# Pairwise bilinear embedding interactions with dense features and a three-layer MLP

A Trainium2 kernel in raw Bass, and a series of changes to it. Each change is traced through the code, then its result is given.

The kernel handles four batches of 512 rows; the first is unrolled and the other three run in a loop on every engine. GpSimd gathers embedding rows for ten chunks of up to four fields. TensorE transposes each chunk into `t_ps`, ScalarE and VectorE split it into a rounded part and a remainder in `parts`, and the sync engine stacks both through `scratch` into one of two `e4` slots. In 105 steps TensorE multiplies `w4` units by `e4`, VectorE multiplies the result by `eT`, and TensorE sums it into `z_ps`, while the MLP of the batch before runs in between. Semaphores with counts per batch order everything: each engine runs its own list in program order and waits for the counts of the others.

## The inputs

The reference program's inputs, by name, type and shape:

~~~text
dense_ctx: float32 [2048, 16]
ids: int32 [2048, 39]
tbl_0: float32 [1000, 32]
tbl_1: float32 [125000, 32]
tbl_2: float32 [12500, 32]
tbl_3: float32 [12500, 32]
tbl_4: float32 [1000, 32]
tbl_5: float32 [1250, 32]
tbl_6: float32 [1000, 32]
tbl_7: float32 [1000, 32]
tbl_8: float32 [12500, 32]
tbl_9: float32 [1000, 32]
tbl_10: float32 [1000, 32]
tbl_11: float32 [1000, 32]
tbl_12: float32 [1250, 32]
tbl_13: float32 [125000, 32]
tbl_14: float32 [1000, 32]
tbl_15: float32 [1000, 32]
tbl_16: float32 [125000, 32]
tbl_17: float32 [1250, 32]
tbl_18: float32 [125000, 32]
tbl_19: float32 [1250, 32]
tbl_20: float32 [1250, 32]
tbl_21: float32 [125000, 32]
tbl_22: float32 [125000, 32]
tbl_23: float32 [12500, 32]
tbl_24: float32 [1000, 32]
tbl_25: float32 [12500, 32]
tbl_26: float32 [1000, 32]
tbl_27: float32 [125000, 32]
tbl_28: float32 [1250, 32]
tbl_29: float32 [1000, 32]
tbl_30: float32 [1000, 32]
tbl_31: float32 [1000, 32]
tbl_32: float32 [1250, 32]
tbl_33: float32 [1000, 32]
tbl_34: float32 [1250, 32]
tbl_35: float32 [1250, 32]
tbl_36: float32 [1250, 32]
tbl_37: float32 [1000, 32]
tbl_38: float32 [12500, 32]
W_top1: float32 [757, 512]
b_top1: float32 [512]
W_top2: float32 [512, 256]
b_top2: float32 [256]
W_top3: float32 [256, 1]
L0_rec_w: float32 [32, 741, 32]
~~~

## The kernel

This version passes the check below.

~~~python
import numpy as np
import concourse.bass as bass
from concourse import mybir
from contextlib import ExitStack
P = 128
F = 39
D = 32
B = 2048
NB = 512
NT = B // NB
TPG = NB // P
C = P // D
NG = -(-F // C)
DENSE = 16
H1, H2 = 512, 256
PAIRS = F * (F - 1) // 2
def fields_in(g):
    return min(C, F - C * g)
def plan():
    units, steps, first_step = [], [], []
    for g in range(NG):
        first_step.append(len(steps))
        start = len(units)
        for gi in range(g + 1):
            js = range(C * g, C * g + fields_in(g))
            for j in js if gi < g else reversed(js):
                if C * gi < j:
                    units.append((g, gi, j))
        for u in range(start, len(units), 2):
            steps.append(list(range(u, min(u + 2, len(units)))))
    first_step.append(len(steps))
    return units, steps, first_step
UNITS, STEPS, FIRST_STEP = plan()
NU, NS = len(UNITS), len(STEPS)
STEP_OF = {u: n for n, us in enumerate(STEPS) for u in us}
UPT = P // C
NZ = -(-(PAIRS + DENSE) // P)
def place_sums():
    free = [(t, v % 4, C * (v // 4)) for t in range(NZ) for v in range(UPT)
            if not (t == NZ - 1 and v % 4 == 0 and C * (v // 4) < DENSE)]
    places, behind_two, behind_three = [], None, None
    for g, gi, j in UNITS:
        n = min(C, j - C * gi)
        if n == 1 and behind_three:
            place, behind_three = behind_three, None
        elif n == 2 and behind_two and behind_two[0] == free[0][0]:
            place, behind_two = behind_two, None
        else:
            place = free.pop(0)
            tile, quad, row = place
            if n == 2:
                behind_two = (tile, quad, row + 2)
            if n == 3 or (n == 2 and fields_in(g) < C):
                behind_three = (tile, quad, row + 3)
                behind_two = behind_two if n == 3 else None
        places.append(place)
    return places
PLACES = place_sums()
WP = 8
NP = NU // WP
SELW = 2 * D - 1
R = 5
assert NU % WP == 0 and NG % R == 0 and NG % 2 == 0
SPLIT_LAG = 1
BRING = {}
for g in range(2, NG):
    BRING.setdefault(max(FIRST_STEP[g - 1], FIRST_STEP[g] - 8), g)
def at(t, per_group, n):
    return per_group * t + n
MLP = ([(1, m, k) for m in range(H1 // P) for k in range(NZ)]
       + [(2, m, k) for m in range(H2 // P) for k in range(H1 // P)]
       + [(3, 0, k) for k in range(H2 // P)])
LAYER_INPUTS = {1: NZ, 2: H1 // P, 3: H2 // P}
ITEM = {(1, m): m for m in range(H1 // P)} | {(2, m): H1 // P + m for m in range(H2 // P)} | {(3, 0): H1 // P + H2 // P}
NI = len(ITEM)
def mlp_pieces(batch):
    done = batch * 3 // 2
    return MLP[done:(batch + 1) * 3 // 2]
def last_step_with(gi):
    return max(STEP_OF[u] for u in range(NU) if UNITS[u][1] == gi)
def last_step_of_tile(tile):
    return max(STEP_OF[u] for u in range(NU) if PLACES[u][0] == tile)
def pieces_for(g):
    def needed(x):
        return -(-(STEPS[FIRST_STEP[x + 1] - 1][-1] + 1) // WP) if x >= 0 else 0
    return range(needed(g - 1), needed(g))
def tower(nc, tables, ids, dense, w, w1, b1, w2, b2, w3, sel_in, ident_in, y):
    F32, F32R, I32 = mybir.dt.float32, mybir.dt.float32r, mybir.dt.int32
    ALU, ACT = mybir.AluOpType, mybir.ActivationFunctionType
    IDX_A = 5 * C
    with ExitStack() as ctx:
        def sb(name, shape, dt=F32):
            return ctx.enter_context(nc.sbuf_tensor(name, shape, dt))
        def sem(name):
            return ctx.enter_context(nc.semaphore(name))
        w4 = sb("w4", [P, NU, P], F32R)
        e_rows = sb("e_rows", [P, R, TPG, P])
        eT = sb("eT", [P, NG, NB])
        parts = sb("parts", [P, 2, NB], F32R)
        e4 = sb("e4", [P, 2, C, NB], F32R)
        prod = sb("prod", [P, 4, 2, NB])
        zT = sb("zT", [P, NZ, NB])
        h1 = sb("h1", [P, H1 // P, NB])
        w1s = sb("w1s", [P, NZ, H1])
        w2s = sb("w2s", [P, H1 // P, H2])
        w3s = sb("w3s", [P, H2 // P])
        b1s = sb("b1s", [P, H1 // P])
        b2s = sb("b2s", [P, H2 // P])
        sel = sb("sel", [P, SELW])
        ident = sb("ident", [P, P])
        dense_g = sb("dense_g", [P, TPG, DENSE])
        idx_a = sb("idx_a", [P, IDX_A * TPG], I32)
        idx_b = sb("idx_b", [P, (F - IDX_A) * TPG], I32)
        stage = h1[:, :, :].rearrange("p m n -> p (m n)").rearrange("p (s n) -> p s n", s=2)
        h2 = zT[:, NZ - H2 // P:NZ, :]
        y_sb = h1[0:1, 0, :]
        scratch = nc.dram_tensor("scratch", (2, C, 2, D, NB), F32, kind="Internal").ap()
        u_ps = ctx.enter_context(nc.psum_tensor("u_ps", [P, 2, 2, NB], F32))
        z_ps = ctx.enter_context(nc.psum_tensor("z_ps", [P, 2, NB], F32))
        t_ps = ctx.enter_context(nc.psum_tensor("t_ps", [P, NB], F32))
        m_ps = ctx.enter_context(nc.psum_tensor("m_ps", [P, NB], F32))
        s_const = sem("s_const")
        s_mlpw = sem("s_mlpw")
        s_idxa = sem("s_idxa")
        s_idxb = sem("s_idxb")
        s_dense = sem("s_dense")
        s_rows = [sem(f"s_rows{r}") for r in range(R)]
        s_tp = sem("s_tp")
        s_eh = sem("s_eh")
        s_et = sem("s_et")
        s_el = sem("s_el")
        s_scr = sem("s_scr")
        s_e4 = [sem("s_e40"), sem("s_e41")]
        s_stage = [sem("s_stage0"), sem("s_stage1")]
        s_wh = sem("s_wh")
        s_wl = sem("s_wl")
        s_held = sem("s_held")
        s_pad = sem("s_pad")
        s_u = sem("s_u")
        s_mul = sem("s_mul")
        s_red = sem("s_red")
        s_z = sem("s_z")
        s_zc = sem("s_zc")
        s_m = sem("s_m")
        s_mc = sem("s_mc")
        s_y = sem("s_y")
        ROWS = 16 * TPG
        E4 = 16 * 2
        E4_GROUP = E4 * NG // 2
        def rows_count(g):
            return ROWS * sum(fields_in(x) for x in range(g % R, g + 1, R))
        def rows_group(g):
            return rows_count(NG - R + g % R)
        def e4_count(g):
            return E4 * (g // 2 + 1)
        def hold(eng):
            eng.sem_inc(s_held, 1)
        block = ctx.enter_context(nc.Block())
        @block.gpsimd
        def _(pool):
            def group(t, first):
                for g in range(NG):
                    if g == 0:
                        pool.wait_ge(s_idxa, at(t, 16, 16))
                        hold(pool)
                    if C * g == IDX_A:
                        pool.wait_ge(s_idxb, at(t, 16, 16))
                        hold(pool)
                    if not first or g >= R:
                        pool.wait_ge(s_tp, at(t, NG, g - R + 1))
                        hold(pool)
                    for q in range(fields_in(g)):
                        f = C * g + q
                        idx, col = (idx_a, f * TPG) if f < IDX_A else (idx_b, (f - IDX_A) * TPG)
                        for n in range(TPG):
                            pool.indirect_dma_start(
                                e_rows[:, g % R, n, D * q:D * q + D], None, tables[f],
                                bass.IndirectOffsetOnAxis(ap=idx[:, col + n:col + n + 1], axis=0),
                            ).then_inc(s_rows[g % R], 16)
            group(0, True)
            with pool.Fori(1, NT) as t:
                group(t, False)
        @block.sync
        def _(sp):
            def load_piece(k):
                if k >= NP:
                    return
                if k >= 2:
                    sp.wait_ge(s_wl, k - 1)
                for r in range(4):
                    sp.dma_start(stage[D * r:D * r + D, k % 2, :],
                                 w[:, k * WP * P:(k + 1) * WP * P]).then_inc(s_stage[k % 2], 16)
            def stack_chunk(t, g, first):
                nj = fields_in(g)
                here = scratch[g % 2, 0:nj]
                if not first or g >= 2:
                    sp.wait_ge(s_e4[g % 2], at(t, E4_GROUP, e4_count(g) - E4))
                    hold(sp)
                sp.wait_ge(s_eh, at(t, NG, g + 1))
                hold(sp)
                sp.dma_start(here[:, 0], parts[0:D * nj, 0, :].bitcast(F32)).then_inc(s_scr, 16)
                sp.wait_ge(s_el, at(t, NG, g + 1))
                hold(sp)
                sp.dma_start(here[:, 1], parts[0:D * nj, 1, :].bitcast(F32)).then_inc(s_scr, 16)
                if not first or g >= 2:
                    sp.wait_ge(s_u, at(t, NS, FIRST_STEP[g - 1] if g >= 2 else FIRST_STEP[NG - 1 + g] - NS))
                    hold(sp)
                sp.wait_ge(s_scr, at(t, 32 * NG, 32 * (g + 1)))
                hold(sp)
                for r in range(2):
                    sp.dma_start(e4[2 * D * r:2 * D * (r + 1), g % 2, 0:nj, :].bitcast(F32),
                                 here.rearrange("j h a n -> (h a) j n")).then_inc(s_e4[g % 2], 16)
            def group(t, first):
                if not first:
                    sp.wait_ge(s_z, at(t, 1, 0))
                    hold(sp)
                    sp.wait_ge(s_tp, at(t, NG, 0))
                    hold(sp)
                dense_rows = dense[0:1] if first else dense[bass.ds(t, 1)]
                idx_rows = ids[0:1] if first else ids[bass.ds(t, 1)]
                next_rows = ids[1:2] if first else ids[bass.ds(t + 1, 1)]
                sp.dma_start(idx_b[:, :], idx_rows[:, :, IDX_A * TPG:].rearrange("t p n -> p (t n)")).then_inc(s_idxb, 16)
                sp.dma_start(dense_g[:, :, :], dense_rows.rearrange("t p n d -> p (t n) d")).then_inc(s_dense, 16)
                for g in range(NG):
                    if first:
                        for k in pieces_for(g):
                            load_piece(k + 2)
                    stack_chunk(t, g, first)
                    if C * (g + 1) == IDX_A:
                        sp.dma_start(idx_a[:, :], next_rows[:, :, 0:IDX_A * TPG].rearrange("t p n -> p (t n)")).then_inc(s_idxa, 16)
            sp.dma_start(idx_a[:, :], ids[0, :, 0:IDX_A * TPG]).then_inc(s_idxa, 16)
            sp.dma_start(ident[:, :], ident_in).then_inc(s_const, 16)
            load_piece(0)
            sp.dma_start(sel[:, :], sel_in).then_inc(s_const, 16)
            load_piece(1)
            group(0, True)
            with sp.Fori(1, NT) as t:
                group(t, False)
            sp.wait_ge(s_idxa, 16 * (NT + 1))
        @block.tensor
        def _(pe):
            def transpose_chunk(t, g, first):
                pe.wait_ge(s_rows[g % R], at(t, rows_group(g), rows_count(g)))
                if not first or g >= 1:
                    pe.wait_ge(s_et, at(t, NG, g))
                n = D * fields_in(g)
                for b in range(TPG):
                    last = nc.tensor.transpose(t_ps[0:n, b * P:b * P + P], e_rows[:, g % R, b, 0:n], ident[:, :])
                last.then_inc(s_tp, 1)
            def interact(t, n, first):
                g = UNITS[STEPS[n][0]][0]
                if n in FIRST_STEP:
                    pe.wait_ge(s_e4[g % 2], at(t, E4_GROUP, e4_count(g)))
                    if first:
                        pe.wait_ge(s_wl, max(pieces_for(g), default=0) + 1)
                if n >= 2:
                    pe.wait_ge(s_mul, at(t, NS, n - 1))
                for i, u in enumerate(STEPS[n]):
                    last = nc.tensor.matmul(u_ps[:, n % 2, i, :], w4[:, u, :], e4[:, g % 2, UNITS[u][2] - C * g, :],
                                            start=True, stop=True)
                last.then_inc(s_u, 1)
            def reduce(t, batch, first):
                pe.wait_ge(s_mul, at(t, NS, batch[-1] + 1))
                for n in batch:
                    for i, u in enumerate(STEPS[n]):
                        tile, quad, row = PLACES[u]
                        opens = (tile, quad) not in [x[:2] for x in PLACES[:u]]
                        closes = (tile, quad) not in [x[:2] for x in PLACES[u + 1:]] and (tile, quad) != (NZ - 1, 0)
                        if tile >= 2 and tile not in [x[0] for x in PLACES[:u]]:
                            pe.wait_ge(s_zc, at(t, NZ, tile - 1))
                        last = nc.tensor.matmul(z_ps[D * quad:D * quad + D, tile % 2, :],
                                                sel[:, D - 1 - row:2 * D - 1 - row], prod[:, n % 4, i, :],
                                                start=opens, stop=closes, skip_group_check=True)
                    last.then_inc(s_red, 1)
            def add_dense(t):
                pe.wait_ge(s_dense, at(t, 16, 16))
                for b in range(TPG):
                    last = nc.tensor.matmul(z_ps[0:DENSE, (NZ - 1) % 2, b * P:b * P + P], dense_g[:, b, :],
                                            ident[:, :], start=False, stop=b == TPG - 1, skip_group_check=True)
                last.then_inc(s_z, 1)
            def mlp_piece(t, layer, m, k):
                if (layer, m, k) == (1, 0, 0):
                    pe.wait_ge(s_mlpw, 16 * 5)
                    pe.wait_ge(s_zc, at(t, NZ, NZ))
                elif k == 0:
                    pe.wait_ge(s_mc, at(t, NI, ITEM[layer, m]))
                stop = k == LAYER_INPUTS[layer] - 1
                if layer == 1:
                    last = nc.tensor.matmul(m_ps[:, :], w1s[:, k, m * P:m * P + P], zT[:, k, :], start=k == 0, stop=stop)
                elif layer == 2:
                    last = nc.tensor.matmul(m_ps[:, :], w2s[:, k, m * P:m * P + P], h1[:, k, :], start=k == 0, stop=stop)
                else:
                    last = nc.tensor.matmul(m_ps[0:1, :], w3s[:, k:k + 1], h2[:, k, :], start=k == 0, stop=stop)
                if stop:
                    last.then_inc(s_m, 1)
            def group(t, first):
                transpose_chunk(t, 0, first)
                transpose_chunk(t, 1, first)
                for n in range(0, NS + 2, 2):
                    for x in range(n, min(n + 2, NS)):
                        if x in BRING:
                            transpose_chunk(t, BRING[x], first)
                        interact(t, x, first)
                    if not first:
                        for piece in mlp_pieces(n // 2):
                            mlp_piece(t - 1, *piece)
                    if n >= 2:
                        reduce(t, range(n - 2, min(n, NS)), first)
                add_dense(t)
            pe.wait_ge(s_const, 32)
            group(0, True)
            with pe.Fori(1, NT) as t:
                group(t, False)
            for piece in MLP:
                mlp_piece(NT - 1, *piece)
        @block.scalar
        def _(act):
            def take_chunk(t, g, first):
                n = D * fields_in(g)
                if not first or g >= 1:
                    act.wait_ge(s_scr, at(t, 32 * NG, 32 * g))
                act.wait_ge(s_tp, at(t, NG, g + 1))
                nc.scalar.copy(parts[0:n, 0, :], t_ps[0:n, :]).then_inc(s_eh, 1)
                if not first:
                    act.wait_ge(s_mul, at(t, NS, last_step_with(g) + 1 - NS))
                nc.scalar.copy(eT[0:n, g, :], t_ps[0:n, :]).then_inc(s_et, 1)
            def weights_high(k):
                act.wait_ge(s_stage[k % 2], 64 * (k // 2 + 1))
                nc.scalar.copy(w4[:, k * WP:(k + 1) * WP, :].rearrange("p u n -> p (u n)"),
                               stage[:, k % 2, :]).then_inc(s_wh, 1)
            def take_z(t, tile, first):
                if tile < NZ - 1:
                    act.wait_ge(s_red, at(t, NS, last_step_of_tile(tile) + 1))
                else:
                    act.wait_ge(s_z, at(t, 1, 1))
                if not first and tile == 0:
                    act.wait_ge(s_m, at(t - 1, NI, H1 // P))
                nc.scalar.copy(zT[:, tile, :], z_ps[:, tile % 2, :]).then_inc(s_zc, 1)
            def take_mlp(t, layer, m, dst):
                act.wait_ge(s_m, at(t, NI, ITEM[layer, m] + 1))
                if layer == 1:
                    nc.scalar.activation(h1[:, m, :], m_ps[:, :], ACT.Relu, bias=b1s[:, m:m + 1]).then_inc(s_mc, 1)
                elif layer == 2:
                    nc.scalar.activation(h2[:, m, :], m_ps[:, :], ACT.Relu, bias=b2s[:, m:m + 1]).then_inc(s_mc, 1)
                else:
                    nc.scalar.copy(y_sb, m_ps[0:1, :]).then_inc(s_mc, 1)
                    act.wait_ge(s_mc, at(t, NI, NI))
                    act.sem_inc(s_held, 1)
                    act.dma_start(dst, y_sb).then_inc(s_y, 16)
            def group(t, first):
                if first:
                    for k in pieces_for(0):
                        weights_high(k)
                take_chunk(t, 0, first)
                if first:
                    for k in pieces_for(1):
                        weights_high(k)
                take_chunk(t, 1, first)
                for n in range(0, NS + 2, 2):
                    for x in (n, n + 1):
                        if x in BRING:
                            if first:
                                for k in pieces_for(BRING[x]):
                                    weights_high(k)
                            take_chunk(t, BRING[x], first)
                    if not first:
                        for layer, m, k in mlp_pieces(n // 2):
                            if k == LAYER_INPUTS[layer] - 1:
                                take_mlp(t - 1, layer, m, y[bass.ds(t - 1, 1), :])
                    for tile in range(NZ - 1):
                        if last_step_of_tile(tile) in (n - 2, n - 1):
                            take_z(t, tile, first)
                take_z(t, NZ - 1, first)
                if not first:
                    act.wait_ge(s_y, at(t, 16, 0))
            for dst, src in ((w1s[:, :, :], w1), (w2s[:, :, :], w2), (w3s[:, :], w3), (b1s[:, :], b1), (b2s[:, :], b2)):
                act.dma_start(dst, src).then_inc(s_mlpw, 16)
            group(0, True)
            act.wait_ge(s_mlpw, 16 * 5)
            with act.Fori(1, NT) as t:
                group(t, False)
            for layer, m in ITEM:
                take_mlp(NT - 1, layer, m, y[NT - 1:NT, :])
            act.wait_ge(s_y, 16 * NT)
        @block.vector
        def _(dve):
            def split_chunk(t, g, first):
                n = D * fields_in(g)
                dve.wait_ge(s_et, at(t, NG, g + 1))
                nc.vector.tensor_tensor(parts[0:n, 1, :], eT[0:n, g, :], parts[0:n, 0, :].bitcast(F32),
                                        ALU.subtract).then_inc(s_el, 1)
            def weights_low(k):
                dve.wait_ge(s_wh, k + 1)
                piece = w4[P // 2:P, k * WP:(k + 1) * WP, :].rearrange("p u n -> p (u n)")
                nc.vector.tensor_tensor(piece, stage[P // 2:P, k % 2, :], piece.bitcast(F32),
                                        ALU.subtract).then_inc(s_wl, 1)
            def multiply(t, n, first):
                dve.wait_ge(s_u, at(t, NS, n + 1))
                if n >= 4:
                    dve.wait_ge(s_red, at(t, NS, n - 3))
                elif n == 0 and not first:
                    dve.wait_ge(s_red, at(t, NS, 0))
                k = len(STEPS[n])
                gi = [UNITS[u][1] for u in STEPS[n]]
                e = eT[:, gi[0]:gi[-1] + 1, :]
                if k == 2 and gi[0] == gi[1]:
                    e = e.broadcast_to([P, 2, NB])
                nc.vector.tensor_tensor(prod[:, n % 4, 0:k, :], u_ps[:, n % 2, 0:k, :], e,
                                        ALU.mult).then_inc(s_mul, 1)
            def group(t, first):
                for g in (0, 1):
                    if first:
                        for k in pieces_for(g):
                            weights_low(k)
                    split_chunk(t, g, first)
                for n in range(NS):
                    if n - SPLIT_LAG in BRING:
                        g = BRING[n - SPLIT_LAG]
                        if first:
                            for k in pieces_for(g):
                                weights_low(k)
                        split_chunk(t, g, first)
                    multiply(t, n, first)
            nc.vector.memset(eT[D * fields_in(NG - 1):P, NG - 1, :], 0.0).then_inc(s_pad, 1)
            dve.wait_ge(s_pad, 1)
            group(0, True)
            with dve.Fori(1, NT) as t:
                group(t, False)
def kernel(**inputs):
    import numpy as _np
    import concourse.bacc as _bacc
    from concourse import mybir as _mybir
    from concourse.bass_utils import run_bass_kernel_spmd as _run
    nc = _bacc.Bacc("TRN2", target_bir_lowering=False, num_devices=1)
    arrays = {}
    def give(name, a):
        a = _np.ascontiguousarray(a)
        arrays[f"in_{name}_dram"] = a
        return nc.dram_tensor(f"in_{name}_dram", a.shape, _mybir.dt.from_np(a.dtype), kind="ExternalInput").ap()
    tables = [give(f"tbl_{f}", inputs[f"tbl_{f}"]) for f in range(F)]
    ids = _np.asarray(inputs["ids"])
    by_group = ids.reshape(NT, TPG, P, F).transpose(0, 2, 3, 1).reshape(NT, P, F * TPG)
    ids_in = give("ids", _np.concatenate([by_group, _np.zeros_like(by_group[:1])]))
    dense = _np.asarray(inputs["dense_ctx"]).reshape(NT, TPG, P, DENSE).transpose(0, 2, 1, 3)
    dense_in = give("dense", dense)
    w = _np.asarray(inputs["L0_rec_w"])
    w1 = _np.asarray(inputs["W_top1"])
    w_units = _np.zeros((D, NU, C, D), w.dtype)
    w1_rows = _np.zeros((NZ * P, H1), w1.dtype)
    for u, (g, gi, j) in enumerate(UNITS):
        tile, quad, row = PLACES[u]
        for q in range(min(C, j - C * gi)):
            i = C * gi + q
            pair = i * F - i * (i + 1) // 2 + j - i - 1
            w_units[:, u, q, :] = w[:, pair, :]
            w1_rows[tile * P + D * quad + row + q] = w1[pair]
    w1_rows[(NZ - 1) * P:(NZ - 1) * P + DENSE] = w1[PAIRS:]
    w_in = give("w", w_units.reshape(D, NU * P))
    w1_in = give("w1", w1_rows.reshape(NZ, P, H1).transpose(1, 0, 2))
    w2_in = give("w2", _np.asarray(inputs["W_top2"]).reshape(H1 // P, P, H2).transpose(1, 0, 2))
    w3_in = give("w3", _np.asarray(inputs["W_top3"]).reshape(H2 // P, P).T)
    b1_in = give("b1", _np.asarray(inputs["b_top1"]).reshape(H1 // P, P).T)
    b2_in = give("b2", _np.asarray(inputs["b_top2"]).reshape(H2 // P, P).T)
    sel = _np.zeros((P, SELW), _np.float32)
    for p in range(P):
        sel[p, D - 1 + p // D] = 1.0
    sel_in = give("sel", sel)
    ident_in = give("ident", _np.eye(P, dtype=_np.float32))
    y = nc.dram_tensor("out_y_dram", (NT, NB), _mybir.dt.float32, kind="ExternalOutput").ap()
    tower(nc, tables, ids_in, dense_in, w_in, w1_in, b1_in, w2_in, b2_in, w3_in, sel_in, ident_in, y)
    r = _run(nc, [arrays], core_ids=[0])
    return r.results[0]["out_y_dram"].reshape(B, 1)
~~~

## The check

Each version is built for the chip and then run in the instruction-level simulator with its race detector on. The run must end, and the outputs must be finite and agree with the reference within bounds. A version can fail by a data race (a PSUM bank conflict among them), a semaphore race, a deadlock, NaN or inf, wrong values, a read of memory that it has not written, or a refusal by the build. The simulator fills memory that was never written with NaN and refuses most reads of bytes that still belong to an earlier tile.

## Change 1, to the kernel above

~~~diff
--- before.py
+++ after.py
@@ -61,10 +61,15 @@
 SELW = 2 * D - 1
 R = 5
 assert NU % WP == 0 and NG % R == 0 and NG % 2 == 0
-SPLIT_LAG = 1
-BRING = {}
-for g in range(2, NG):
-    BRING.setdefault(max(FIRST_STEP[g - 1], FIRST_STEP[g] - 8), g)
+LEAD = 8
+SPLIT_LAG = 0
+def bring(steps_ahead, chunks_ahead):
+    places = {}
+    for g in range(2, NG):
+        places.setdefault(max(FIRST_STEP[max(g - chunks_ahead, 1)], FIRST_STEP[g] - steps_ahead), []).append(g)
+    return places
+BRING_FIRST = bring(4, 1)
+BRING = bring(LEAD, 2)
 def at(t, per_group, n):
     return per_group * t + n
 MLP = ([(1, m, k) for m in range(H1 // P) for k in range(NZ)]
@@ -96,7 +101,7 @@
         w4 = sb("w4", [P, NU, P], F32R)
         e_rows = sb("e_rows", [P, R, TPG, P])
         eT = sb("eT", [P, NG, NB])
-        parts = sb("parts", [P, 2, NB], F32R)
+        parts = sb("parts", [P, 2, 2, NB], F32R)
         e4 = sb("e4", [P, 2, C, NB], F32R)
         prod = sb("prod", [P, 4, 2, NB])
         zT = sb("zT", [P, NZ, NB])
@@ -198,10 +203,10 @@
                     hold(sp)
                 sp.wait_ge(s_eh, at(t, NG, g + 1))
                 hold(sp)
-                sp.dma_start(here[:, 0], parts[0:D * nj, 0, :].bitcast(F32)).then_inc(s_scr, 16)
+                sp.dma_start(here[:, 0], parts[0:D * nj, g % 2, 0, :].bitcast(F32)).then_inc(s_scr, 16)
                 sp.wait_ge(s_el, at(t, NG, g + 1))
                 hold(sp)
-                sp.dma_start(here[:, 1], parts[0:D * nj, 1, :].bitcast(F32)).then_inc(s_scr, 16)
+                sp.dma_start(here[:, 1], parts[0:D * nj, g % 2, 1, :].bitcast(F32)).then_inc(s_scr, 16)
                 if not first or g >= 2:
                     sp.wait_ge(s_u, at(t, NS, FIRST_STEP[g - 1] if g >= 2 else FIRST_STEP[NG - 1 + g] - NS))
                     hold(sp)
@@ -298,8 +303,8 @@
                 transpose_chunk(t, 1, first)
                 for n in range(0, NS + 2, 2):
                     for x in range(n, min(n + 2, NS)):
-                        if x in BRING:
-                            transpose_chunk(t, BRING[x], first)
+                        for g in (BRING_FIRST if first else BRING).get(x, ()):
+                            transpose_chunk(t, g, first)
                         interact(t, x, first)
                     if not first:
                         for piece in mlp_pieces(n // 2):
@@ -317,10 +322,10 @@
         def _(act):
             def take_chunk(t, g, first):
                 n = D * fields_in(g)
-                if not first or g >= 1:
-                    act.wait_ge(s_scr, at(t, 32 * NG, 32 * g))
+                if not first or g >= 2:
+                    act.wait_ge(s_scr, at(t, 32 * NG, 32 * (g - 1)))
                 act.wait_ge(s_tp, at(t, NG, g + 1))
-                nc.scalar.copy(parts[0:n, 0, :], t_ps[0:n, :]).then_inc(s_eh, 1)
+                nc.scalar.copy(parts[0:n, g % 2, 0, :], t_ps[0:n, :]).then_inc(s_eh, 1)
                 if not first:
                     act.wait_ge(s_mul, at(t, NS, last_step_with(g) + 1 - NS))
                 nc.scalar.copy(eT[0:n, g, :], t_ps[0:n, :]).then_inc(s_et, 1)
@@ -358,11 +363,11 @@
                 take_chunk(t, 1, first)
                 for n in range(0, NS + 2, 2):
                     for x in (n, n + 1):
-                        if x in BRING:
+                        for g in (BRING_FIRST if first else BRING).get(x, ()):
                             if first:
-                                for k in pieces_for(BRING[x]):
+                                for k in pieces_for(g):
                                     weights_high(k)
-                            take_chunk(t, BRING[x], first)
+                            take_chunk(t, g, first)
                     if not first:
                         for layer, m, k in mlp_pieces(n // 2):
                             if k == LAYER_INPUTS[layer] - 1:
@@ -387,7 +392,7 @@
             def split_chunk(t, g, first):
                 n = D * fields_in(g)
                 dve.wait_ge(s_et, at(t, NG, g + 1))
-                nc.vector.tensor_tensor(parts[0:n, 1, :], eT[0:n, g, :], parts[0:n, 0, :].bitcast(F32),
+                nc.vector.tensor_tensor(parts[0:n, g % 2, 1, :], eT[0:n, g, :], parts[0:n, g % 2, 0, :].bitcast(F32),
                                         ALU.subtract).then_inc(s_el, 1)
             def weights_low(k):
                 dve.wait_ge(s_wh, k + 1)
@@ -414,8 +419,7 @@
                             weights_low(k)
                     split_chunk(t, g, first)
                 for n in range(NS):
-                    if n - SPLIT_LAG in BRING:
-                        g = BRING[n - SPLIT_LAG]
+                    for g in (BRING_FIRST if first else BRING).get(n - SPLIT_LAG, ()):
                         if first:
                             for k in pieces_for(g):
                                 weights_low(k)
~~~

The change double-buffers `parts` by chunk parity, relaxes the `s_scr` wait in `take_chunk` by one chunk, drops the split lag, and gives the first batch its own bring schedule. Two things are to be checked: whether each half of `parts` is rewritten only after its earlier `scratch` copies have landed, and whether the SBUF tensors still fit in a partition with the larger `parts`.

ScalarE's copy in `take_chunk` fills the high half of slot `g % 2`; VectorE's `split_chunk` fills the low half after `s_et`. `stack_chunk` sends both to `scratch`, adding 32 to `s_scr` per chunk, and waits for `32 * (g + 1)` before the next chunk's copies, so counts of two chunks cannot mix. `take_chunk` waits for `32 * (g - 1)`: chunk `g - 2`, the slot's last user, has landed. Its low copy followed `s_el`, so VectorE's read is over too. `NG` is 10, even: in later batches chunk 0 waits for `320 * t - 32`, past the previous chunk 8, and chunk 1 for `320 * t`, past chunk 9.

`parts` grows from 4096 to 8192 bytes per partition. `w4` takes 102400, `eT` 20480, `e4` and `prod` 16384 each, `zT` and `w1s` 12288 each, `e_rows` 10240, `h1` 8192, `w2s` 4096, the small tensors 1676. The total is 212620. The Trainium skill's SBUF page gives 224 KiB less 16 KiB of descriptor scratch, about 208 KiB. Everything fits. The new schedule closes no circle either: in the loop chunk 5 is taken at `n` = 22, ahead of the `take_z` on tile 0 that waits for the fourth layer-1 item, which TensorE ends after step 31, and chunk 6 comes at step 34.

Verdict: it passes the check.

Result: the version passed the check.

## Change 2, on top of change 1

~~~diff
--- before.py
+++ after.py
@@ -61,14 +61,14 @@
 SELW = 2 * D - 1
 R = 5
 assert NU % WP == 0 and NG % R == 0 and NG % 2 == 0
-LEAD = 8
+LEAD = 5
 SPLIT_LAG = 0
 def bring(steps_ahead, chunks_ahead):
     places = {}
     for g in range(2, NG):
         places.setdefault(max(FIRST_STEP[max(g - chunks_ahead, 1)], FIRST_STEP[g] - steps_ahead), []).append(g)
     return places
-BRING_FIRST = bring(4, 1)
+BRING_FIRST = bring(8, 1)
 BRING = bring(LEAD, 2)
 def at(t, per_group, n):
     return per_group * t + n
~~~

The change lowers `LEAD` to 5, so later batches bring most chunks closer to their first use, and makes the first batch bring its chunks up to eight steps ahead. Two things are to be checked: whether the first batch's `weights_high` and `load_piece` waits resolve at the earlier steps, and whether `take_z` on tile 0 gets its `s_m` count without needing a chunk that `take_chunk` handles later.

In the first batch chunks 2 to 9 come at steps 2, 6, 12, 22, 34, 48, 64 and 82, none before `FIRST_STEP[g - 1]`. `weights_high(k)` needs the loads that `sync` issues no later than the gap before `stack_chunk(g)`. The preceding `stack_chunk(g - 1)` needs its own chunk, brought earlier, and steps before `FIRST_STEP[g - 2]`, already past, and `load_piece(k + 2)` needs `weights_low(k)` from the same place. These waits resolve.

In the loop `bring(5, 2)` puts chunk 5 at step 25, so ScalarE takes it at `n` = 24. Tile 0's last unit is in step 20, so `take_z` on it stands at `n` = 22. There it waits for `s_m` at four finished layer-1 items. Piece 23, the last of 24, is in `mlp_pieces(15)`, which TensorE runs after `interact` of step 31.

TensorE stops at step 27: it needs `s_mul` for step 25. VectorE, with `SPLIT_LAG` 0, runs `split_chunk` of chunk 5 before multiplying step 25 and waits for `s_et`. That comes from `take_chunk` of chunk 5, behind ScalarE's `take_z`. The circle is closed with `s_m` one item short.

Verdict: it deadlocks.

Result: the version deadlocked.

~~~text
DeadlockException: Deadlock detected!
simulate(): machine quiescent with 35 timeline(s) still parked — deadlock:
  core 0 I-1463: parked on SemWait { wait: SyncWait { sync_type: semaphore, id: 111, ant_name: Some("s_eh"), wait_mode: sem_ge_reg, wait_value: None, wait_reg: Some("SP_tmp_1460") }, receive_overhead_ns: 0 }
  core 0 I-2512: parked on DeviceAcquire { device: Engine { engine: PE, component: WAIT_STAGE }, role: OTHER, parts: DeviceParts { mask: 65535, mode: 0 } }
  core 0 I-2512: parked on SemWait { wait: SyncWait { sync_type: semaphore, id: 124, ant_name: Some("s_mul"), wait_mode: sem_ge_reg, wait_value: None, wait_reg: Some("PE_tmp_2509") }, receive_overhead_ns: 29 }
  core 0 I-2513: parked on DeviceAcquire { device: Engine { engine: PE, component: WAIT_STAGE }, role: OTHER, parts: DeviceParts { mask: 65535, mode: 0 } }
[cut]
~~~

## Change 3, on top of change 1

~~~diff
--- before.py
+++ after.py
@@ -61,14 +61,14 @@
 SELW = 2 * D - 1
 R = 5
 assert NU % WP == 0 and NG % R == 0 and NG % 2 == 0
-LEAD = 8
-SPLIT_LAG = 0
+LEAD = 12
+SPLIT_LAG = 1
 def bring(steps_ahead, chunks_ahead):
     places = {}
     for g in range(2, NG):
         places.setdefault(max(FIRST_STEP[max(g - chunks_ahead, 1)], FIRST_STEP[g] - steps_ahead), []).append(g)
     return places
-BRING_FIRST = bring(4, 1)
+BRING_FIRST = bring(8, 1)
 BRING = bring(LEAD, 2)
 def at(t, per_group, n):
     return per_group * t + n
@@ -101,7 +101,7 @@
         w4 = sb("w4", [P, NU, P], F32R)
         e_rows = sb("e_rows", [P, R, TPG, P])
         eT = sb("eT", [P, NG, NB])
-        parts = sb("parts", [P, 2, 2, NB], F32R)
+        parts = sb("parts", [P, 2, NB], F32R)
         e4 = sb("e4", [P, 2, C, NB], F32R)
         prod = sb("prod", [P, 4, 2, NB])
         zT = sb("zT", [P, NZ, NB])
@@ -203,10 +203,10 @@
                     hold(sp)
                 sp.wait_ge(s_eh, at(t, NG, g + 1))
                 hold(sp)
-                sp.dma_start(here[:, 0], parts[0:D * nj, g % 2, 0, :].bitcast(F32)).then_inc(s_scr, 16)
+                sp.dma_start(here[:, 0], parts[0:D * nj, 0, :].bitcast(F32)).then_inc(s_scr, 16)
                 sp.wait_ge(s_el, at(t, NG, g + 1))
                 hold(sp)
-                sp.dma_start(here[:, 1], parts[0:D * nj, g % 2, 1, :].bitcast(F32)).then_inc(s_scr, 16)
+                sp.dma_start(here[:, 1], parts[0:D * nj, 1, :].bitcast(F32)).then_inc(s_scr, 16)
                 if not first or g >= 2:
                     sp.wait_ge(s_u, at(t, NS, FIRST_STEP[g - 1] if g >= 2 else FIRST_STEP[NG - 1 + g] - NS))
                     hold(sp)
@@ -322,10 +322,10 @@
         def _(act):
             def take_chunk(t, g, first):
                 n = D * fields_in(g)
-                if not first or g >= 2:
-                    act.wait_ge(s_scr, at(t, 32 * NG, 32 * (g - 1)))
+                if not first or g >= 1:
+                    act.wait_ge(s_scr, at(t, 32 * NG, 32 * g))
                 act.wait_ge(s_tp, at(t, NG, g + 1))
-                nc.scalar.copy(parts[0:n, g % 2, 0, :], t_ps[0:n, :]).then_inc(s_eh, 1)
+                nc.scalar.copy(parts[0:n, 0, :], t_ps[0:n, :]).then_inc(s_eh, 1)
                 if not first:
                     act.wait_ge(s_mul, at(t, NS, last_step_with(g) + 1 - NS))
                 nc.scalar.copy(eT[0:n, g, :], t_ps[0:n, :]).then_inc(s_et, 1)
@@ -392,7 +392,7 @@
             def split_chunk(t, g, first):
                 n = D * fields_in(g)
                 dve.wait_ge(s_et, at(t, NG, g + 1))
-                nc.vector.tensor_tensor(parts[0:n, g % 2, 1, :], eT[0:n, g, :], parts[0:n, g % 2, 0, :].bitcast(F32),
+                nc.vector.tensor_tensor(parts[0:n, 1, :], eT[0:n, g, :], parts[0:n, 0, :].bitcast(F32),
                                         ALU.subtract).then_inc(s_el, 1)
             def weights_low(k):
                 dve.wait_ge(s_wh, k + 1)
~~~

The change returns `parts` to a single buffer and `SPLIT_LAG` to 1, and brings chunks up to 12 steps ahead in later batches and 8 in the first. Two things are to be checked: whether chunks 2 and 3, brought at one step, pass through `parts` without a circular wait, and whether `take_z` on tile 0 gets its `s_m` count although chunk 6 is brought at step 30.

In the loop chunks 2 and 3 both stand at step 2. TensorE's transpose of chunk 3 waits for its gathered rows and for `s_et` of chunk 2, the copy out of `t_ps`, and then `interact` of step 2 can run. ScalarE's `take_chunk` of chunk 3 waits for `s_scr` at 96 within the batch, both copies of chunk 2. The low copy needs `split_chunk` of chunk 2, which VectorE reaches at step 3, after multiplying step 2. It runs ahead of chunk 3's split in the same list, and `stack_chunk(2)` issues both copies before its `s_u` wait. Every wait is on something earlier.

Tile 0's last step is 20, so `take_z` stands at `n` = 22 and needs four layer-1 items. The fourth ends in `mlp_pieces(15)`, after step 31. Chunk 5, first read at step 30, is taken at step 18. The transpose of chunk 6 at step 30 needs its gathered rows and `s_et` of chunk 5. `interact` of step 31 needs the product of step 29, while VectorE meets chunk 6 at step 31. `s_m` reaches its count without `take_chunk` of chunk 6.

Verdict: it passes the check.

Result: the version passed the check.

## Change 4, on top of change 1

~~~diff
--- before.py
+++ after.py
@@ -61,15 +61,13 @@
 SELW = 2 * D - 1
 R = 5
 assert NU % WP == 0 and NG % R == 0 and NG % 2 == 0
-LEAD = 8
+SMALL = 3
+PER_TWO = 4
+STEPS_BEFORE = 10
 SPLIT_LAG = 0
-def bring(steps_ahead, chunks_ahead):
-    places = {}
-    for g in range(2, NG):
-        places.setdefault(max(FIRST_STEP[max(g - chunks_ahead, 1)], FIRST_STEP[g] - steps_ahead), []).append(g)
-    return places
-BRING_FIRST = bring(4, 1)
-BRING = bring(LEAD, 2)
+BRING = {}
+for g in range(2, NG):
+    BRING.setdefault(FIRST_STEP[g - 1] + (0 if g - 1 <= SMALL else STEPS_BEFORE), []).append(g)
 def at(t, per_group, n):
     return per_group * t + n
 MLP = ([(1, m, k) for m in range(H1 // P) for k in range(NZ)]
@@ -79,16 +77,19 @@
 ITEM = {(1, m): m for m in range(H1 // P)} | {(2, m): H1 // P + m for m in range(H2 // P)} | {(3, 0): H1 // P + H2 // P}
 NI = len(ITEM)
 def mlp_pieces(batch):
-    done = batch * 3 // 2
-    return MLP[done:(batch + 1) * 3 // 2]
+    return MLP[batch * PER_TWO // 2:(batch + 1) * PER_TWO // 2]
+Z_FREE = next(b for b in range(NS) if (1, H1 // P - 1, NZ - 1) in mlp_pieces(b))
 def last_step_with(gi):
     return max(STEP_OF[u] for u in range(NU) if UNITS[u][1] == gi)
 def last_step_of_tile(tile):
     return max(STEP_OF[u] for u in range(NU) if PLACES[u][0] == tile)
-def pieces_for(g):
-    def needed(x):
-        return -(-(STEPS[FIRST_STEP[x + 1] - 1][-1] + 1) // WP) if x >= 0 else 0
-    return range(needed(g - 1), needed(g))
+def pieces_with(g):
+    def until(x):
+        return min(NP, 2 + 3 * x) if x >= 0 else 0
+    assert g + 1 == NG or WP * until(g) > STEPS[FIRST_STEP[g + 2] - 1][-1]
+    return range(until(g - 1), until(g))
+def pieces_until(g):
+    return pieces_with(g - 1).stop if g else 1
 def tower(nc, tables, ids, dense, w, w1, b1, w2, b2, w3, sel_in, ident_in, y):
     F32, F32R, I32 = mybir.dt.float32, mybir.dt.float32r, mybir.dt.int32
     ALU, ACT = mybir.AluOpType, mybir.ActivationFunctionType
@@ -227,10 +228,10 @@
                 sp.dma_start(idx_b[:, :], idx_rows[:, :, IDX_A * TPG:].rearrange("t p n -> p (t n)")).then_inc(s_idxb, 16)
                 sp.dma_start(dense_g[:, :, :], dense_rows.rearrange("t p n d -> p (t n) d")).then_inc(s_dense, 16)
                 for g in range(NG):
+                    stack_chunk(t, g, first)
                     if first:
-                        for k in pieces_for(g):
+                        for k in pieces_with(g):
                             load_piece(k + 2)
-                    stack_chunk(t, g, first)
                     if C * (g + 1) == IDX_A:
                         sp.dma_start(idx_a[:, :], next_rows[:, :, 0:IDX_A * TPG].rearrange("t p n -> p (t n)")).then_inc(s_idxa, 16)
             sp.dma_start(idx_a[:, :], ids[0, :, 0:IDX_A * TPG]).then_inc(s_idxa, 16)
@@ -257,7 +258,7 @@
                 if n in FIRST_STEP:
                     pe.wait_ge(s_e4[g % 2], at(t, E4_GROUP, e4_count(g)))
                     if first:
-                        pe.wait_ge(s_wl, max(pieces_for(g), default=0) + 1)
+                        pe.wait_ge(s_wl, pieces_until(g))
                 if n >= 2:
                     pe.wait_ge(s_mul, at(t, NS, n - 1))
                 for i, u in enumerate(STEPS[n]):
@@ -303,7 +304,7 @@
                 transpose_chunk(t, 1, first)
                 for n in range(0, NS + 2, 2):
                     for x in range(n, min(n + 2, NS)):
-                        for g in (BRING_FIRST if first else BRING).get(x, ()):
+                        for g in BRING.get(x, ()):
                             transpose_chunk(t, g, first)
                         interact(t, x, first)
                     if not first:
@@ -353,27 +354,24 @@
                     act.sem_inc(s_held, 1)
                     act.dma_start(dst, y_sb).then_inc(s_y, 16)
             def group(t, first):
-                if first:
-                    for k in pieces_for(0):
-                        weights_high(k)
-                take_chunk(t, 0, first)
-                if first:
-                    for k in pieces_for(1):
-                        weights_high(k)
-                take_chunk(t, 1, first)
+                for g in (0, 1):
+                    take_chunk(t, g, first)
+                    if first:
+                        for k in pieces_with(g):
+                            weights_high(k)
                 for n in range(0, NS + 2, 2):
                     for x in (n, n + 1):
-                        for g in (BRING_FIRST if first else BRING).get(x, ()):
+                        for g in BRING.get(x, ()):
+                            take_chunk(t, g, first)
                             if first:
-                                for k in pieces_for(g):
+                                for k in pieces_with(g):
                                     weights_high(k)
-                            take_chunk(t, g, first)
                     if not first:
                         for layer, m, k in mlp_pieces(n // 2):
                             if k == LAYER_INPUTS[layer] - 1:
                                 take_mlp(t - 1, layer, m, y[bass.ds(t - 1, 1), :])
                     for tile in range(NZ - 1):
-                        if last_step_of_tile(tile) in (n - 2, n - 1):
+                        if max(last_step_of_tile(tile) // 2 + 1, Z_FREE) == n // 2:
                             take_z(t, tile, first)
                 take_z(t, NZ - 1, first)
                 if not first:
@@ -414,16 +412,16 @@
                                         ALU.mult).then_inc(s_mul, 1)
             def group(t, first):
                 for g in (0, 1):
+                    split_chunk(t, g, first)
                     if first:
-                        for k in pieces_for(g):
+                        for k in pieces_with(g):
                             weights_low(k)
-                    split_chunk(t, g, first)
                 for n in range(NS):
-                    for g in (BRING_FIRST if first else BRING).get(n - SPLIT_LAG, ()):
+                    for g in BRING.get(n - SPLIT_LAG, ()):
+                        split_chunk(t, g, first)
                         if first:
-                            for k in pieces_for(g):
+                            for k in pieces_with(g):
                                 weights_low(k)
-                        split_chunk(t, g, first)
                     multiply(t, n, first)
             nc.vector.memset(eT[D * fields_in(NG - 1):P, NG - 1, :], 0.0).then_inc(s_pad, 1)
             dve.wait_ge(s_pad, 1)
~~~

The change reschedules chunk bringing, loads weight pieces after each chunk by a fixed count, runs two MLP pieces per batch of steps, and holds `take_z` until `Z_FREE`. Two things are to be checked: whether the `s_wl` wait on `pieces_until` covers every `w4` unit a group reads, and whether chunk 5, brought at its own first step, reaches `e4` without a circular wait.

Through groups 0 to 9 the kernel reads 3, 10, 21, 36, 55, 78, 105, 136, 171 and 200 units, which are 1, 2, 3, 5, 7, 10, 14, 17, 22 and 25 pieces of 8. `pieces_until` gives 1, 2, 5, 8, 11, 14, 17, 20, 23 and 25, never fewer. Group 0's piece comes with chunk 0; for `g` from 1 the pieces behind the count for group `g` are prepared by chunk `g - 1`, before `FIRST_STEP[g]`. VectorE runs `split_chunk` before `weights_low`, and `sync` runs `stack_chunk` before the loads, so neither holds up its own chunk.

Chunk 5 is brought at 20 + 10 = 30, its first step. TensorE transposes it before `interact` of step 30 waits for `s_e4`. ScalarE takes it at `n` = 30; its `take_z` on tile 0, at `n` = 22, needs `mlp_pieces(11)` and the sums of step 20, which TensorE runs between steps 23 and 24. VectorE splits it after ScalarE's copies, between multiplying step 29 and step 30. `stack_chunk(5)` asks for `s_u` at 20, already reached, and its pieces 11 to 13 were prepared at step 12. The `e4` load therefore lands while TensorE waits, and no link needs step 30.

Verdict: it passes the check.

Result: the version passed the check.

## Change 5, on top of change 4

~~~diff
--- before.py
+++ after.py
@@ -61,9 +61,9 @@
 SELW = 2 * D - 1
 R = 5
 assert NU % WP == 0 and NG % R == 0 and NG % 2 == 0
-SMALL = 3
+SMALL = 1
 PER_TWO = 4
-STEPS_BEFORE = 10
+STEPS_BEFORE = 8
 SPLIT_LAG = 0
 BRING = {}
 for g in range(2, NG):
~~~

The change sets `SMALL` to 1 and `STEPS_BEFORE` to 8, which moves the steps at which chunks from 3 on are brought and at which the first batch's accompanying weight pieces are prepared. Two things are to be checked: whether the moved `weights_low` calls still satisfy each group's `s_wl` wait, and whether every chunk is transposed no later than the `interact` step that waits for it on `s_e4`.

`pieces_with(2)` is pieces 5 to 7, prepared with chunk 2 at step 2; group 3 waits for `s_wl` at 8 at step 12. Pieces 8 to 10 move to step 14 and group 4 waits for 11 at step 20. Later pairs keep the same order: pieces 11 to 13 at step 20 for step 30, up to pieces 23 and 24 at step 64 for step 90. By the counts, the `s_wl` waits hold.

`FIRST_STEP` is 0, 2, 6, 12, 20, 30 and on. For chunk 3, `g - 1` is 2, above `SMALL`, so it is brought at 6 + 8 = 14, while its first step is 12.

In the first batch TensorE comes to `interact` of step 12 and waits for `s_e4[1]` at `e4_count(3)`, 64; chunk 1 has given 32. The other 32 come from `stack_chunk(3)`, where `sync` waits for `s_eh` at 4. ScalarE's copy in `take_chunk` of chunk 3 waits for `s_tp` at 4, and three transposes have run. The fourth stands at step 14 in TensorE's own list, behind step 12. The circle is closed.

Verdict: it deadlocks.

Result: the version deadlocked.

~~~text
DeadlockException: Deadlock detected!
simulate(): machine quiescent with 10 timeline(s) still parked — deadlock:
  Core 0: PE waits for SP, SP waits for ACT, ACT waits for PE.
  The program has branches, so an instruction said to be still to come may never run.
  Core 0: PE is stuck at I-1647 (EventSemaphore, just before kernel.py:265): s_e41 (Sem116) is 32 and must be >= 64. SP I-1158 (DMACopy, kernel.py:217) would add 16, but comes 6 instructions after I-1149, where SP is stuck; 17 more instructions would add to it.
  Core 0: SP is stuck at I-1149 (EventSemaphore, just before kernel.py:207): s_eh (Sem111) is 3 and must be >= 4. ACT I-3263 (TensorCopy, kernel.py:329) would add 1, but ACT is stuck at it; 16 more instructions would add to it.
[cut]
~~~

## Change 6, on top of change 4

~~~diff
--- before.py
+++ after.py
@@ -61,13 +61,14 @@
 SELW = 2 * D - 1
 R = 5
 assert NU % WP == 0 and NG % R == 0 and NG % 2 == 0
-SMALL = 3
 PER_TWO = 4
-STEPS_BEFORE = 10
+LEAD = 10
 SPLIT_LAG = 0
 BRING = {}
 for g in range(2, NG):
-    BRING.setdefault(FIRST_STEP[g - 1] + (0 if g - 1 <= SMALL else STEPS_BEFORE), []).append(g)
+    BRING.setdefault(max(FIRST_STEP[g - 1], FIRST_STEP[g] - LEAD), []).append(g)
+START = {g: x for x, gs in BRING.items() for g in gs} | {NG: NS}
+START[2] = 0
 def at(t, per_group, n):
     return per_group * t + n
 MLP = ([(1, m, k) for m in range(H1 // P) for k in range(NZ)]
@@ -83,13 +84,10 @@
     return max(STEP_OF[u] for u in range(NU) if UNITS[u][1] == gi)
 def last_step_of_tile(tile):
     return max(STEP_OF[u] for u in range(NU) if PLACES[u][0] == tile)
-def pieces_with(g):
-    def until(x):
-        return min(NP, 2 + 3 * x) if x >= 0 else 0
-    assert g + 1 == NG or WP * until(g) > STEPS[FIRST_STEP[g + 2] - 1][-1]
-    return range(until(g - 1), until(g))
-def pieces_until(g):
-    return pieces_with(g - 1).stop if g else 1
+def pieces_at(n):
+    return [k for k in range(2, NP) if 3 * (k - 2) == n]
+for n in range(NS):
+    assert 2 + sum(len(pieces_at(x)) for x in range(n + 1)) > STEPS[n][-1] // WP
 def tower(nc, tables, ids, dense, w, w1, b1, w2, b2, w3, sel_in, ident_in, y):
     F32, F32R, I32 = mybir.dt.float32, mybir.dt.float32r, mybir.dt.int32
     ALU, ACT = mybir.AluOpType, mybir.ActivationFunctionType
@@ -229,9 +227,12 @@
                 sp.dma_start(dense_g[:, :, :], dense_rows.rearrange("t p n d -> p (t n) d")).then_inc(s_dense, 16)
                 for g in range(NG):
                     stack_chunk(t, g, first)
-                    if first:
-                        for k in pieces_with(g):
-                            load_piece(k + 2)
+                    if first and g < 2:
+                        load_piece(g + 2)
+                    elif first:
+                        for n in range(START[g], START[g + 1]):
+                            for k in pieces_at(n):
+                                load_piece(k + 2)
                     if C * (g + 1) == IDX_A:
                         sp.dma_start(idx_a[:, :], next_rows[:, :, 0:IDX_A * TPG].rearrange("t p n -> p (t n)")).then_inc(s_idxa, 16)
             sp.dma_start(idx_a[:, :], ids[0, :, 0:IDX_A * TPG]).then_inc(s_idxa, 16)
@@ -257,8 +258,8 @@
                 g = UNITS[STEPS[n][0]][0]
                 if n in FIRST_STEP:
                     pe.wait_ge(s_e4[g % 2], at(t, E4_GROUP, e4_count(g)))
-                    if first:
-                        pe.wait_ge(s_wl, pieces_until(g))
+                if first and (n == 0 or STEPS[n][-1] // WP > STEPS[n - 1][-1] // WP):
+                    pe.wait_ge(s_wl, STEPS[n][-1] // WP + 1)
                 if n >= 2:
                     pe.wait_ge(s_mul, at(t, NS, n - 1))
                 for i, u in enumerate(STEPS[n]):
@@ -357,15 +358,14 @@
                 for g in (0, 1):
                     take_chunk(t, g, first)
                     if first:
-                        for k in pieces_with(g):
-                            weights_high(k)
+                        weights_high(g)
                 for n in range(0, NS + 2, 2):
                     for x in (n, n + 1):
                         for g in BRING.get(x, ()):
                             take_chunk(t, g, first)
-                            if first:
-                                for k in pieces_with(g):
-                                    weights_high(k)
+                        if first:
+                            for k in pieces_at(x):
+                                weights_high(k)
                     if not first:
                         for layer, m, k in mlp_pieces(n // 2):
                             if k == LAYER_INPUTS[layer] - 1:
@@ -414,14 +414,13 @@
                 for g in (0, 1):
                     split_chunk(t, g, first)
                     if first:
-                        for k in pieces_with(g):
-                            weights_low(k)
+                        weights_low(g)
                 for n in range(NS):
                     for g in BRING.get(n - SPLIT_LAG, ()):
                         split_chunk(t, g, first)
-                        if first:
-                            for k in pieces_with(g):
-                                weights_low(k)
+                    if first:
+                        for k in pieces_at(n):
+                            weights_low(k)
                     multiply(t, n, first)
             nc.vector.memset(eT[D * fields_in(NG - 1):P, NG - 1, :], 0.0).then_inc(s_pad, 1)
             dve.wait_ge(s_pad, 1)
~~~

The change brings chunks up to ten steps ahead and spreads the first batch's weight pieces one per three steps, with `interact` waiting on `s_wl` per piece. Two things are to be checked: whether each `load_piece` that `sync` issues between `stack_chunk` calls can finish before the next chunk is needed, and whether every `w4` unit is covered by an `s_wl` wait before its matmul.

`load_piece(k + 2)` waits for `weights_low(k)`, which VectorE runs at step `3 * (k - 2)` for `k` from 2. From chunk 2 on, `sync` issues after `stack_chunk(g)` only loads whose step lies in `range(START[g], START[g + 1])`; `START` is 0, 6, 12, 20, 32, 46, 62, 80 for chunks 2 to 9. VectorE passes those steps before it splits chunk `g + 1`, so no load waits on a later chunk. After `stack_chunk(7)` the last one, `load_piece(24)`, needs piece 22 at step 60; chunk 8 is brought at 62 and first read at 72. Piece 4, due at step 6, is loaded after `stack_chunk(2)`, whose chunk came at step 2.

`interact` waits for `s_wl` at `STEPS[n][-1] // WP + 1` whenever the last unit of a step enters a new piece. The last unit is the higher of the two, so a step straddling two pieces waits for both, and every earlier piece is counted already. The build-time `assert` shows that this piece is scheduled at step `n` or earlier, before VectorE multiplies step `n`, so the wait needs nothing beyond step `n - 1`.

Verdict: it passes the check.

Result: the version passed the check.

## Change 7, on top of change 4

~~~diff
--- before.py
+++ after.py
@@ -62,8 +62,8 @@
 R = 5
 assert NU % WP == 0 and NG % R == 0 and NG % 2 == 0
 SMALL = 3
-PER_TWO = 4
-STEPS_BEFORE = 10
+PER_TWO = 3
+STEPS_BEFORE = 8
 SPLIT_LAG = 0
 BRING = {}
 for g in range(2, NG):
@@ -371,7 +371,7 @@
                             if k == LAYER_INPUTS[layer] - 1:
                                 take_mlp(t - 1, layer, m, y[bass.ds(t - 1, 1), :])
                     for tile in range(NZ - 1):
-                        if max(last_step_of_tile(tile) // 2 + 1, Z_FREE) == n // 2:
+                        if last_step_of_tile(tile) in (n - 2, n - 1):
                             take_z(t, tile, first)
                 take_z(t, NZ - 1, first)
                 if not first:
~~~

The change runs three MLP pieces per two batches of steps, shortens `STEPS_BEFORE` to 8, and lets `take_z` follow each tile's last step without regard to `Z_FREE`. Two things are to be checked: whether `take_z` on tile 0 gets its `s_m` count without needing a chunk that `take_chunk` handles later, and whether `h2` is fully read before `take_z` overwrites the `zT` tiles it shares.

Tile 0's last unit is in step 20, so `take_z` on it stands at `n` = 22 in ScalarE's list and waits for `s_m` at four items of the batch before. With `PER_TWO` 3, `mlp_pieces(11)` ends at piece 17, the third item. Piece 23, the fourth item's last, is in `mlp_pieces(15)`, which TensorE runs after `interact` of steps 30 and 31.

Step 30 is chunk 5's first and waits for `s_e4[1]`. Chunk 5 is now brought at 20 + 8 = 28: TensorE transposes it there, but its `take_chunk` on ScalarE is at `n` = 28, behind `take_z`. So `s_eh` stays at five chunks for the batch, `stack_chunk(5)` on `sync` waits for the sixth, and no `e4` load is issued. TensorE waits for `sync`, `sync` for ScalarE, and ScalarE for TensorE's fourth item.

`h2` is `zT` tiles 4 and 5. Layer 3 ends with piece 33 in `mlp_pieces(22)`, and ScalarE waits for it at `n` = 44; `take_z` on tile 4 stands at `n` = 92. That place holds, but the loop's first pass never reaches it.

Verdict: it deadlocks.

Result: the version deadlocked.

~~~text
DeadlockException: Deadlock detected!
simulate(): machine quiescent with 7 timeline(s) still parked — deadlock:
  Core 0: PE waits for SP, SP waits for ACT, ACT waits for PE.
  The program has branches, so an instruction said to be still to come may never run.
  Core 0: PE is stuck at I-2538 (RegisterAlu, just before kernel.py:265): s_e41 (Sem116) is 224 and must be >= 256. SP I-1385 (DMACopy, kernel.py:217) adds 16 on each pass of its loop, and SP is stuck in that loop at I-1463; 9 more instructions would add to it.
  Core 0: SP is stuck at I-1463 (EventSemaphore, just before kernel.py:207): s_eh (Sem111) is 15 and must be >= 16. ACT I-3351 (TensorCopy, kernel.py:329) adds 1 on each pass of its loop, and ACT is stuck in that loop at I-3422; 9 more instructions would add to it.
[cut]
~~~
